# Image token mixing, attention, normalisation, expert-choice routing and expert feed-forward layers

A Trainium2 kernel in raw Bass, and a series of changes to it. Each change is traced through the code, then its result is given.

The first part is a software pipeline over 32 images: `steps` calls each engine's `emit` with images at fixed lags, so that at step t `a` is image t, `b` t − 1, `c` t − 2, `d` t − 3 and `m` t − 4. GpSimd builds columns, operators and normalisation factors, the tensor engine does the products and transposes in eight PSUM banks, VectorE does butterflies and statistics, and ScalarE does exponentials and PSUM copies. Most per-image buffers come in two or four copies chosen by `p` or `r`, and every order between engines is a counted semaphore wait. The sync engine stores the `Bs` and `Yp` rows of each image. The second part selects tokens per expert, gathers their rows, runs the two feed-forward layers in split precision and scatters the results back with accumulation.

## The inputs

The reference program's inputs, by name, type and shape:

~~~text
x: float32 [32, 256, 256, 1]
cls_tok: float32 [1, 1, 256]
L0_tok_Wa: float32 [1024, 1]
L0_tok_ba: float32 [1]
L0_tok_Wd1: float32 [3072, 3]
L0_tok_bd1: float32 [3]
L0_tok_Wd2: float32 [12288, 3]
L0_tok_bd2: float32 [3]
L0_tok_Wd3: float32 [49152, 3]
L0_tok_bd3: float32 [3]
L0_attn_R: float32 [256, 256]
L0_ffn_gate_w: float32 [8, 256]
L0_ffn_ln_gamma: float32 [256]
L0_ffn_ln_beta: float32 [256]
L0_ffn_fc1s: float32 [8, 1024, 256]
L0_ffn_b1s: float32 [8, 1024]
L0_ffn_fc2s: float32 [8, 256, 1024]
L0_ffn_b2s: float32 [8, 256]
~~~

## The kernel

This version passes the check below. Parts that the changes do not touch are left out, as marked.

~~~python
from contextlib import ExitStack
import concourse.bass as bass
from concourse import mybir
ALU = mybir.AluOpType
ACT = mybir.ActivationFunctionType
AX_X = mybir.AxisListType.X
F32 = mybir.dt.float32
F32R = mybir.dt.float32r
BF16 = mybir.dt.bfloat16
F16 = mybir.dt.float16
I32 = mybir.dt.int32
P = 128
NB = 32
HB = 16
NH = 2
D = 256
NT = 257
NE = 8
NF = 1024
KTOK = NB * NT // NE
NJ = 10
CG = 8
DG = D + NE
LEAF = 4
SLOTS = [P] * 8 + [KTOK - 8 * P]
CHUNKS = [(0, 3), (3, 6), (6, 9)]
TAIL_W = sum(SLOTS[6:])
EPS = 1e-5
MASKED = -1.0e9
PARTS = ((0, 0), (0, 1), (1, 0))
BITS = 26
EARLY = 28
CONST = {}
# ... lines 34 to 39 left out
NCONST = _at
def build_program(nc, x, cls_tok, Wa, ba, Wd1, bd1, Wd2, bd2, Wd3, bd3, R, gate_w, gate_wT, gamma, beta,
                  fc1T, b1, fc2T, b2, b2T, const, out, debug=None):
    ctx = ExitStack()
    with ctx:
        def sb(name, shape, dt=F32):
            return ctx.enter_context(nc.sbuf_tensor(name, shape, dt))
        def sem(name):
            return ctx.enter_context(nc.semaphore(name))
        rows = nc.dram_tensor("rows", [NB * NT, DG], F32).ap()
        out_rows = out.rearrange("b t d -> (b t) d")
        bank = [ctx.enter_context(nc.psum_tensor(f"bank{i}", [P, 512], F32)) for i in range(8)]
        Zb, Hb, Tb, Rb, Sb, Pb, Ab0, Ab1 = bank
        Ab = [Ab0, Ab1]
        LG = [Zb[0:CG * NJ, 0:HB * CG], Ab1[0:CG * NJ, 0:HB * CG]]
        ZP = Hb
        Lb = [bank[0], bank[1], bank[6]]
        RB = [{1: [bank[3 * h + k][:, 0:384] for k in range(3)], 3: [bank[3 * h + k][:, 384:480] for k in range(3)],
               2: [bank[6][:, 0:192], bank[6][:, 192:384], bank[7][:, 0:192]]} for h in range(NH)]
        RA = [bank[3 * h][:, 480:512] for h in range(NH)]
        C = sb("C", [P, NCONST])
        def cst(name):
            return C[:, CONST[name][0]:CONST[name][1]]
        ident = cst("ident")
# ... lines 64 to 72 left out
        GL = sb("GL", [P, NB, NH, NE])
        GM = sb("GM", [P, NB, NH, NE])
        sd0 = sb("sd0", [P, NB, NH])
        dm = sb("dm", [P, NB, NH])
        GV = sb("GV", [P, NH, 2, 4, NB])
        V = sb("V", [P, 2, NT])
# ... lines 79 to 84 left out
        TR = [sb(f"TR{i}", [P, 2]) for i in range(2)]
# ... lines 86 to 98 left out
        TB = sb("TB", [P, 2, NT + 3], BF16)
# ... lines 100 to 102 left out
        SM = sb("SM", [P, 9, 3])
# ... lines 104 to 119 left out
        def sb(name, shape, dt=F32):
            return phase.enter_context(nc.sbuf_tensor(name, shape, dt))
        BIG = sb("BIG", [P, NB * NH * D])
        XS = BIG[:, :].rearrange("p (h g b c) -> p h g b c", h=NH, b=NB, c=CG)
        ARENA = sb("ARENA", [P, 10816])
        a = [0]
        def cut(n):
            a[0] += n
            assert a[0] <= 10816, a[0]
            return ARENA[:, a[0] - n:a[0]]
        WP = cut(NH * D * NJ).rearrange("p (h c j) -> p h c j", h=NH, c=D)
# ... lines 131 to 139 left out
        OP = [cut(LEAF * P).rearrange("p (g m) -> p g m", g=LEAF) for _ in range(2)]
# ... lines 141 to 144 left out
        PTS = [cut(384) for _ in range(2)]
        U = [cut(NH * DG).rearrange("p (h c) -> p h c", h=NH) for _ in range(2)]
# ... lines 147 to 152 left out
        ET = [sb(f"ET{i}", [P, 2, NT]) for i in range(2)]
        GT = [sb(f"GT{i}", [P, 2, NE + NT]) for i in range(2)]
# ... lines 155 to 157 left out
        ST = [sb(f"ST{i}", [P, 16]) for i in range(2)]
# ... lines 159 to 164 left out
        OB = sb("OB", [P, NB, LEAF * CG])
        bw8 = sb("bw8", [CG * NJ, HB, LEAF * CG])
        TUG = sb("TUG", [P, NB, NH, NE])
        TEG = sb("TEG", [P, NB, NH, NE])
        TST = sb("TST", [P, NB + 4, 16])
        LM = sb("LM", [CG * NJ, NB, CG])
# ... lines 171 to 176 left out
        CX = sb("CX", [P, DG])
# ... lines 178 to 184 left out
        WH = [[ctx.enter_context(nc.sbuf_tensor(f"w{l}{'hl'[i]}{eh}", [P, k, n], F32R)) for i in range(2)]
              for l, k, n in ((1, 2, NF), (2, 8, D)) for eh in range(2)]
        w1s, w2s = WH[0:2], WH[2:4]
        hT = [[ctx.enter_context(nc.sbuf_tensor(f"h{'hl'[i]}{p}", [P, 8, 384], F32R)) for i in range(2)]
              for p in range(2)]
        raw = ctx.enter_context(nc.sbuf_tensor("raw", [P, 2 * NF], F32))
        yT = [[ctx.enter_context(nc.sbuf_tensor(f"y{'hl'[i]}{p}", [P, 2, 384], F32R)) for i in range(2)]
              for p in range(2)]
        oT = ctx.enter_context(nc.sbuf_tensor("oT", [P, 2, TAIL_W], F32))
        ob = [ctx.enter_context(nc.sbuf_tensor(f"ob{i}", [P, D], F32)) for i in range(3)]
        yg = [ctx.enter_context(nc.sbuf_tensor(f"yg{i}", [P, 9, DG], F32)) for i in range(2)]
# ... lines 196 to 202 left out
        def after(eng, name, count):
            if not isinstance(count, int) or count > 0:
                eng.wait_ge(s[name], count)
        def apart(eng):
            eng.nop(nofuse=True)
        LAG = 4
        UNROLL = 4
        W0, W1 = NE + 129, NE + NT
        KEYS = ((NE, W0), (W0 + NE, W0 + W1))
        class Step:
            def __init__(self, i, k):
                self.n, self.p, self.r = i * UNROLL + k, k % 2, k % 4
                self.h = i * (UNROLL // 2) + k // 2
                self.i, self.k = i, k
            def back(self, d):
                return Step(self.i, self.k - d)
        HEAD, TAIL = 8, 28
        def steps(eng, emit):
            def images(i, k, bounded):
                return [Step(i, k)] + [Step(i, k + d) if not bounded or 0 <= k + d < NB else None
                                       for d in range(1, -LAG - 1, -1)]
            for k in range(HEAD):
                emit(*images(0, k, True))
            with eng.Fori(HEAD // UNROLL, TAIL // UNROLL) as i:
                for k in range(UNROLL):
                    emit(*images(i, k, False))
            for k in range(TAIL, NB + LAG):
                emit(*images(0, k, True))
# ... lines 231 to 238 left out
        def place_bank(job, t):
            return bank[6 + t % 2] if isinstance(job.q, int) and job.q == 0 else bank[7]
        SLICES = range(NF // P)
        CUT = {3: (11, 22, 32, 42, 52, 62, 72, 72), 2: (10, 20, 30, 40, 48, 48, 48, 48)}
        TERMS = [(f, i, k) for f in SLICES for i, k in PARTS]
        OT_AT, OB_AT = (2, 4, 6), (3, 5, 7)
        TURN_AT, HIGH_AT, LOW_AT, BACK_AT = 3, 4, 5, 6
        WHIGH_AT = (1, 3)
        def flat(weights, half):
            return weights[:, :, :].rearrange("p a b -> p (a b)")[:, half * NF:(half + 1) * NF]
        def second(prev, f):
            cut = CUT[3 if prev.c < 2 else 2]
            return [(n // len(TERMS), n % len(TERMS)) for n in range(cut[f - 1] if f else 0, cut[f])]
        def ring(job, f):
            return (job.k * 8 + f) % 3
        def spread(tiles, at, steps_):
            return [tile for i, tile in enumerate(tiles) if (i + 1) * steps_ // (len(tiles) + 1) == at]
        def back_bank(t):
            return bank[4 + t % 2][:, 0:D] if t < 8 else bank[4][:, D:2 * D]
        def jobs(eng, emit):
            def one(el, k):
                if isinstance(el, int) and el == 0 and k < 3:
# ... lines 261 to 279 left out
        def _(sp):
# ... lines 281 to 286 left out
            XH = BIG[:, :].rearrange("p (h g m) -> p h g m", h=NH, g=D // CG)
# ... lines 288 to 310 left out
            rows_img = rows.rearrange("(b t) d -> b (t d)", b=NB)
            def emit(_t, _nxt, _a, _b, _c, _d, m):
                if m:
                    dst = out_img[bass.ds(m.n, 1), D:].rearrange("b (h p d) -> p (b h) d", h=NH, p=P)
                    sp.wait_ge(s["base"], m.n + 1)
                    sp.dma_start(dst, Bs[m.p][:, :, :]).then_inc(s[f"base_st{m.p}"], 16)
                    dst = rows_img[bass.ds(m.n, 1), DG:].rearrange("b (h p d) -> p (b h) d", h=NH, p=P)[:, :, 0:D]
                    sp.wait_ge(s["yp"], m.n + 1)
                    sp.dma_start(dst, Yp[m.p][:, :, :]).then_inc(s[f"yp_st{m.p}"], 16)
# ... lines 320 to 347 left out
        def _(po):
# ... lines 349 to 354 left out
            g.tensor_tensor(cst8[:, 3:4], cst8[:, 2:3], mhalf[:, 0:1], ALU.pow).then_inc(s["cls_p"], 1)
            def columns(m):
                after(po, "xc", m.n)
                after(po, "z_done", m.n - 1)
                xv = XS[:, :, :, bass.ds(m.n, 1), :].rearrange("p h g b c -> p h g (b c)")
                x0, x1 = xv[:, :, :, 0::2], xv[:, :, :, 1::2]
                dst = Xc[m.p]
                g.tensor_tensor(L1.rearrange("p h (g c) -> p h g c", c=CG // 2), x0, x1, ALU.add).then_inc(s["xc_l"], 1)
                g.tensor_tensor(dst[:, :, 128:256].rearrange("p h (g c) -> p h g c", c=CG // 2), x0, x1, ALU.subtract)
                po.wait_ge(s["xc_l"], m.n + 1)
                g.tensor_tensor(dst[:, :, 0:64], L1[:, :, 0::2], L1[:, :, 1::2], ALU.add)
                g.tensor_tensor(dst[:, :, 64:128], L1[:, :, 0::2], L1[:, :, 1::2], ALU.subtract).then_inc(s["xc"], 1)
            def operators(m):
                after(po, "z_done", m.n - 1)
                apart(po)
                blocks = OB[:, bass.ds(m.n, 1), :].rearrange("p b (g k) -> p (b g) k", g=LEAF)
                g.tensor_tensor(OP[m.p].rearrange("p g (r k) -> p g r k", k=CG),
                                blocks.unsqueeze(2).to_broadcast([P, LEAF, P // CG, CG]),
                                cst("blocks").rearrange("p (r k) -> p r k", k=CG).unsqueeze(1)
                                .to_broadcast([P, LEAF, P // CG, CG]), ALU.mult).then_inc(s["wide"], 1)
            def emit(t, nxt, _a, b, _c, d, m):
                st = ST[t.p]
                if d:
                    po.wait_ge(s["eg_ev"], d.n + 1)
                    apart(po)
                    g.tensor_copy(TEG[:, bass.ds(d.n, 1), :, :].rearrange("p b h e -> p (b h) e"), Ex[d.r][:, :, D:DG])\
                        .then_inc(s["teg"], 1)
                if m:
                    po.wait_ge(s["u"], m.n + 1)
                    apart(po)
                    g.tensor_copy(TUG[:, bass.ds(m.n, 1), :, :].rearrange("p b h e -> p (b h) e"), U[m.p][:, :, D:DG])\
                        .then_inc(s["tug"], 1)
                if b:
                    after(po, "hcE", b.n - 1)
                    po.wait_ge(s["st0"], b.n + 1)
                if m:
                    po.wait_ge(s["st1"], m.n + 1)
                apart(po)
                g.tensor_scalar(A6[:, 0:4], st[:, 1:8:2], EPS, None, ALU.add)
                g.tensor_scalar(nm[t.p][:, :], st[:, 0:8:2], -1.0, None, ALU.mult)
                g.tensor_scalar(A6[:, 4:6], st[:, 5:8:2], 1.0 + EPS, EPS * EPS, ALU.mult, ALU.add)\
                    .then_inc(s["var"], 1)
                po.wait_ge(s["var"], t.n + 1)
                g.tensor_tensor(st[:, 8:14], A6[:, :], mhalf[:, :], ALU.pow).then_inc(s["pow"], 1)
                po.wait_ge(s["pow"], t.n + 1)
                apart(po)
                g.tensor_tensor(N6[t.p][:, 0:4], st[:, 8:12], nm[t.p][:, :], ALU.mult)
                g.tensor_tensor(N6[t.p][:, 4:6], st[:, 12:14], nm[t.p][:, 2:4], ALU.mult)
                g.tensor_scalar(O1[t.p][:, :], st[:, 10:12], 1.0, None, ALU.add).then_inc(s["nrm"], 1)
                if nxt:
                    columns(nxt)
                    if isinstance(t.n, int) and t.n == HEAD - 1:
                        po.wait_ge(s["w8"], 2)
                    operators(nxt)
                g.tensor_copy(TST[:, bass.ds(t.n, 1), :].rearrange("p b k -> p (b k)"), st[:, :]).then_inc(s["tab"], 1)
                if isinstance(t.n, int) and t.n == 0:
                    po.wait_ge(s["cls_d"], 2)
                    g.tensor_tensor(cpw[:, 2:4], cpw[:, 0:2], mhalf[:, 0:2], ALU.pow).then_inc(s["cls_p"], 1)
                if isinstance(t.n, int) and t.n == 2:
                    for q in range(2, 4):
                        po.wait_ge(s[f"ld_x{q}"], 16)
            for q in range(2):
                po.wait_ge(s[f"ld_x{q}"], 16)
            columns(Step(0, 0))
            po.wait_ge(s["w8"], 1)
            operators(Step(0, 0))
            po.wait_ge(s["st_set"], 2)
            steps(po, emit)
            def low(eh, q, layer, half):
                hi, lo = (w1s, w2s)[layer][eh]
                po.wait_ge(s["whi"], (q * 2 + layer) * 2 + half + 1)
                rest = g.tensor_tensor(flat(lo, half), raw[:, half * NF:(half + 1) * NF], flat(hi, half), ALU.subtract)
                rest.then_inc(s[f"wlo{half}"], 1)
            for layer in range(2):
                for half in range(2):
                    low(0, 0, layer, half)
            tok = bass.IndirectOffsetOnAxis
            def gather(job, t):
                eh, m = job.eh, SLOTS[t]
                po.wait_ge(s["ixd"], job.q * 9 + t + 1)
                apart(po)
                g.indirect_dma_start(out=yg[eh][0:m, t, :], out_offset=None, in_=rows,
                                     in_offset=tok(ap=idx[eh][0:m, t:t + 1], axis=0))\
                    .then_inc(s[f"gat{eh}{t // 3}"], 16)
            def keep_index(job):
                eh = job.eh
                if not isinstance(job.q, int) or job.q > 1:
                    for r in range(3):
                        po.wait_ge(s[f"scat{r}"], (job.q - 1) * 48)
                apart(po)
                g.tensor_copy(sidx[eh][:, 0:8], idx[eh][:, 0:8])
                g.tensor_copy(sidx[eh][0:SLOTS[8], 8:9], idx[eh][0:SLOTS[8], 8:9]).then_inc(s["idc"], 1)
            def scatter(job, t):
                m = SLOTS[t]
                po.wait_ge(s["omul"], job.q * 9 + t + 1)
                if t == 0:
                    po.wait_ge(s["idc"], job.q + 1)
                    for r in range(3):
                        after(po, f"scat{r}", job.q * 48)
                apart(po)
                g.indirect_dma_start(out=out_rows, out_offset=tok(ap=sidx[job.eh][0:m, t:t + 1], axis=0),
                                     in_=ob[t % 3][0:m, :], in_offset=None, compute_op=ALU.add)\
# ... lines 457 to 464 left out
            keep_index(Job(0, 0))
            def emit(prev, cur, nxt, _tiles):
                split = nxt and cur.q_next and cur.c != 1
                far = Job(cur.el, cur.k + 2) if cur and (cur.q_next or cur.c == 0) else None
                if far and isinstance(far.q, int) and far.q == 0:
                    far = None
                tail = prev and prev.c == 2
                for u in range(3):
                    if prev and not tail:
                        scatter(prev, prev.t0 + u)
                    if far:
                        gather(far, far.t0 + u)
                    if split and u:
                        low(1 - cur.eh, cur.q + 1, cur.c // 2, u - 1)
                for u in range(3):
                    if tail:
                        scatter(prev, prev.t0 + u)
                if cur and cur.c == 1 and cur.q_next:
                    keep_index(Job(cur.el, cur.k + 2))
            jobs(po, emit)
        @block.scalar
        def _(act):
# ... lines 487 to 491 left out
            A = nc.scalar
            for h in range(NH):
                for n, levels in enumerate(((1, 3), (2,))):
                    act.wait_ge(s["rep"], 2 * h + n + 1)
                    for lv in levels:
                        last = A.activation(bsum[h][lv], RB[h][lv][1], ACT.Copy)
                    last.then_inc(s["wp_v"], 1)
            def mix_exp(i):
                act.wait_ge(s["z_c"], 3 * i + 3)
                A.activation(z2[:, i, 1:NJ], z2[:, i, 1:NJ], ACT.Exp)
                A.activation(z2[:, i, 0:1], zz[:, i, 0:1], ACT.Exp, scale=-1.0).then_inc(s["z_e"], 1)
            mix_exp(0)
            def mix_table(i):
                act.wait_ge(s["w8_mm"], i + 1)
                A.activation(OB[:, i * HB:(i + 1) * HB, :].rearrange("p b k -> p (b k)"), ZP[:, :], ACT.Copy)\
                    .then_inc(s["w8"], 1)
            mix_table(0)
            def base_rows(m, h):
                if h == 0:
                    after(act, f"base_st{m.p}", m.h * 16)
                half = A.activation(Bs[m.p][:, h, :], H1[m.p][:, h, :], ACT.Identity,
                                    bias=N6[m.p][:, 2 + h:3 + h], scale=O1[m.p][:, h:h + 1])
                if h == 1:
                    half.then_inc(s["base"], 1)
            def emit(t, _nxt, _a, b, c, d, m):
                if isinstance(t.n, int) and t.n == EARLY + 7:
                    act.wait_ge(s["gt_c"], 6)
                    A.activation(GM[:, 0:EARLY, :, :], GL[:, 0:EARLY, :, :], ACT.Tanh).then_inc(s["gt_t"], 1)
                if isinstance(t.n, int) and t.n == 2:
                    act.wait_ge(s["cls_d"], 3)
                    A.activation(cgl[:, :], cgl[:, :], ACT.Tanh).then_inc(s["cls_a"], 1)
                if isinstance(t.n, int) and t.n == 3:
                    act.wait_ge(s["lg_mm"], 2)
                    mix_exp(1)
                if d:
                    after(act, "pt", d.n - 1)
                    after(act, "u", d.n - 1)
                    after(act, "rv", d.n - 1)
                    act.wait_ge(s["nmax"], d.n + 1)
                    A.activation(Pr[d.p][:, 0:129], Sb[:, KEYS[0][0]:KEYS[0][1]], ACT.Exp, bias=nmx[d.p][:, 0:1],
                                 accum_out=rsm[d.p][:, 0:1])
                    A.activation(Pr[d.p][:, 129:386], Sb[:, KEYS[1][0]:KEYS[1][1]], ACT.Exp, bias=nmx[d.p][:, 1:2],
                                 accum_out=rsm[d.p][:, 1:2]).then_inc(s["pexp"], 1)
                old = t.back(LAG + 1) if not isinstance(t.n, int) or t.n > LAG else None
                if c:
                    after(act, "sm", c.n - 1)
                    act.wait_ge(s["et"], c.n + 1)
                    A.activation(ET[c.p][:, :, 1:NT], Tb[:, :].rearrange("p (c t) -> p c t", c=2), ACT.Copy)\
                        .then_inc(s["et_ev"], 1)
                if d:
                    after(act, "av", d.n - 1)
                    act.wait_ge(s["pt"], d.n + 1)
                    A.activation(PTS[d.p][:, :], Pb[:, 0:384], ACT.Copy).then_inc(s["pt_ev"], 1)
                if old:
                    for h in range(NH):
                        base_rows(old, h)
                if c:
                    act.wait_ge(s["er"], c.n + 1)
                    A.activation(GT[c.p][:, :, NE + 1:], Rb[:, :].rearrange("p (c t) -> p c t", c=2), ACT.Copy)\
                        .then_inc(s["er_ev"], 1)
                if b:
                    after(act, "av", b.n - 3)
                    act.wait_ge(s["nrm"], t.n + 1)
                    for h in range(NH):
                        last = A.activation(Ex[b.r][:, h, 0:D], hc[b.r][:, h, :], ACT.Identity,
                                            bias=N6[t.p][:, h:h + 1], scale=ST[t.p][:, 8 + h:9 + h])
                    last.then_inc(s["hcE"], 1)
                if m:
                    after(act, f"yp_st{m.p}", m.h * 16)
                    act.wait_ge(s["nrm"], t.n + 1)
                    for h in range(NH):
                        last = A.activation(Yp[m.p][:, h, :], H1[m.p][:, h, :], ACT.Identity,
                                            bias=N6[t.p][:, 4 + h:5 + h], scale=ST[t.p][:, 12 + h:13 + h])
                    last.then_inc(s["yp"], 1)
                if isinstance(t.n, int) and t.n == 4:
                    mix_table(1)
            steps(act, emit)
            for h in range(NH):
                base_rows(Step(0, NB - 1), h)
            act.wait_ge(s["pt"], NB)
            act.wait_ge(s["pt_ev"], NB)
            A.activation(halves, cst("halves"), ACT.Copy).then_inc(s["halves"], 1)
            def high(eh, q, layer, half):
                hi = (w1s, w2s)[layer][eh][0]
                act.wait_ge(s[f"wld{half}"], (q * 2 + layer + 1) * 16)
                A.activation(flat(hi, half), raw[:, half * NF:(half + 1) * NF], ACT.Copy).then_inc(s["whi"], 1)
            def high_rows(job):
                act.wait_ge(s["yr"], job.j + 1)
                after(act, "hmm", (job.j - 1) * 8)
                for d in range(2):
                    last = A.activation(yT[job.p][0][:, d, 0:job.w], bank[2 + d][:, 0:job.w], ACT.Copy)
                last.then_inc(s["yhi"], 1)
# ... lines 584 to 586 left out
            def hidden(cur, f):
# ... lines 588 to 591 left out
                A.activation(h[:, 0:cur.w], h[:, 0:cur.w], ACT.Gelu_apprx_tanh,
                             bias=b1s[:, bass.ds(cur.e, 1), f]).then_inc(s["hact"], 1)
                act.wait_ge(s["hact"], n)
                A.activation(hT[cur.p][0][:, f, 0:cur.w], h[:, 0:cur.w], ACT.Copy).then_inc(s["hhi"], 1)
            def weighed(prev, t):
                m = SLOTS[t]
# ... lines 598 to 605 left out
                A.activation(ob[t % 3][0:m, :], src, ACT.Copy,
                             scale=yg[prev.eh][0:m, t, bass.ds(prev.e + D, 1)]).then_inc(s["omul"], 1)
            def emit(prev, cur, nxt, _tiles):
                for f in SLICES:
                    if cur:
                        hidden(cur, f)
                    if cur and cur.q_next and cur.c != 1 and f in WHIGH_AT:
                        high(1 - cur.eh, cur.q + 1, cur.c // 2, WHIGH_AT.index(f))
                    if nxt and f == HIGH_AT:
                        high_rows(nxt)
                    if prev and prev.c < 2 and f in OB_AT:
                        weighed(prev, prev.t0 + OB_AT.index(f))
                    if prev and prev.c == 2 and f == BACK_AT:
                        for t in range(prev.t0, prev.t1):
                            weighed(prev, t)
# ... lines 621 to 628 left out
        def _(pe):
            T = nc.tensor
# ... lines 631 to 655 left out
            def logits(i, n0, n1):
                for n in range(n0, n1):
                    h, c = n // ng, n % ng
                    if c == 0:
                        pe.wait_ge(s["wp"], h + 1)
                        pe.wait_ge(s[f"ld_x{2 * i + h}"], 16)
                    last = T.matmul(LG[i], WP[:, h, c * CG:(c + 1) * CG, :].rearrange("p c j -> p (c j)"),
                                    XS[:, h, c, i * HB:(i + 1) * HB, :].rearrange("p b c -> p (b c)"),
                                    start=(n == 0), stop=(n == NH * ng - 1))
                if n1 == NH * ng:
                    last.then_inc(s["lg_mm"], 1)
            def mix_rows(i):
                after(pe, "w8", i)
                pe.wait_ge(s["lg_r"], i + 1)
                T.matmul(ZP[0:HB, 0:NJ], lgr[:, i * HB:(i + 1) * HB], cst("pick")[0:CG * NJ, :], start=True, stop=True)\
                    .then_inc(s["z_mm"], 1)
            def mix_turned(i):
                pe.wait_ge(s["bw_t"], i + 1)
                T.matmul(ZP[0:CG * NJ, 32:32 + HB], bw[:, i, :, :].rearrange("p j a -> p (j a)"), ident[0:HB, 0:HB],
                         start=True, stop=True).then_inc(s["z_mm"], 1)
            def mix_spread(i):
                pe.wait_ge(s["bw_c"], i + 1)
                T.matmul(ZP[:, :], cst("fold")[0:CG * NJ, :], bw8[:, :, :].rearrange("p b k -> p (b k)"),
                         start=True, stop=True).then_inc(s["w8_mm"], 1)
# ... lines 680 to 696 left out
            last.then_inc(s["g_cls"], 1)
            def keys(c, e):
                for j in range(2):
                    last = T.matmul(Rb[:, e * D:(e + 1) * D], Rw[:, j, e * P:(e + 1) * P], ET[c.p][:, j, 1:NT],
                                    start=(j == 0), stop=(j == 1))
                if e == 1:
                    last.then_inc(s["er"], 1)
            def emit(t, _nxt, a, _b, c, d, _m):
                early = isinstance(t.n, int) and t.n < 4
                if early and t.n == 3:
                    mix_rows(1)
                if c:
                    after(pe, "et_ev", c.n)
                    pe.wait_ge(s["hcE"], c.n + 1)
                    for j in range(2):
                        for h in range(NH):
                            last = T.transpose(Tb[:, j * D + h * P:j * D + (h + 1) * P],
                                               Ex[c.r][:, h, j * P:(j + 1) * P], ident)
                    last.then_inc(s["et"], 1)
                if a:
                    after(pe, "q", a.n)
                    pe.wait_ge(s["wide"], a.n + 1)
                    pe.wait_ge(s["xc"], a.n + 1)
                    X, Z = Xc[a.p], Zb[:, :].rearrange("p (h c) -> p h c", h=NH)
                    T.matmul(Z[:, :, 128:256], OP[a.p][:, 3, :], X[:, :, 128:256], start=True, stop=True)
                    T.matmul(Z[:, :, 64:128], OP[a.p][:, 2, :], X[:, :, 64:128], start=True, stop=True)
                    T.matmul(Z[:, :, 0:64], OP[a.p][:, 0, :], X[:, :, 0:64], start=True, stop=False)
                    T.matmul(Z[:, :, 0:64].rearrange("p h (c s) -> p h c s", s=2), OP[a.p][:, 1, :],
                             X[:, :, 0:64].rearrange("p h (c s) -> p h c s", s=2)[:, :, :, ::-1],
                             start=False, stop=True).then_inc(s["z_done"], 1)
                    if early and t.n < 2:
                        logits(1, (10, 24)[t.n], (24, 44)[t.n])
                    if early and t.n == 3:
                        mix_turned(1)
                if d:
                    after(pe, "pt_ev", d.n)
                    pe.wait_ge(s["eg_ev"], d.n + 1)
                    pe.wait_ge(s["pexp"], d.n + 1)
                    for q, c0 in enumerate((1, 130, 258)):
                        last = T.transpose(Pb[:, q * P:(q + 1) * P], Pr[d.p][:, c0:c0 + P], ident)
                    last.then_inc(s["pt"], 1)
                if c:
                    after(pe, "er_ev", c.n)
                    pe.wait_ge(s["et_ev"], c.n + 1)
                    for e in range(2):
                        keys(c, e)
                if early and t.n == 3:
                    mix_spread(1)
                    pe.wait_ge(s["lg_m"], 2)
                if d:
                    after(pe, "u", d.n)
                    pe.wait_ge(s["pt_ev"], d.n + 1)
                    T.matmul(Ab[0][:, 0:DG], PTS[d.p][:, 0:P], Ex[d.r][:, 0, :], start=True, stop=True)
                    T.matmul(Ab[1][:, 0:DG], PTS[d.p][:, P:2 * P], Ex[d.r][:, 0, :], start=True, stop=False)
                    T.matmul(Ab[1][:, 0:DG], PTS[d.p][:, 2 * P:3 * P], Ex[d.r][:, 1, :], start=False, stop=True)\
                        .then_inc(s["av"], 1)
                if c:
                    after(pe, "pexp", c.n)
                    pe.wait_ge(s["er_ev"], c.n + 1)
                    for h, (c0, w) in enumerate(((0, W0), (W0, W1))):
                        for j in range(2):
                            T.matmul(Sb[:, c0:c0 + w], ET[c.p][:, j, 1 + h * P:1 + (h + 1) * P], GT[c.p][:, j, 0:w],
                                     start=(j == 0), stop=False)
                        last = T.matmul(Sb[:, c0 + w - P:c0 + w], identb[:, :], causalb[:, :], start=False, stop=True)
                    last.then_inc(s["sm"], 1)
                if early and t.n == 2:
                    logits(1, 44, 64)
            steps(pe, emit)
            pe.wait_ge(s["vsp_t"], 2)
            for h in range(NH):
# ... lines 767 to 771 left out
            for n in range(BITS):
                for eh in range(2):
                    after(pe, f"t_tried{eh}", n - 1)
                    total = bank[1 + 2 * eh + n % 2][:, 0:1]
                    T.matmul(total, cst("same"), kcol[:, 0:1], start=True, stop=False)
                    pe.wait_ge(s[f"cn{eh}"], n + 1)
                    T.matmul(total, sameh[:, :], cnt[eh][:, :], start=False, stop=True).then_inc(s[f"thr{eh}"], 1)
# ... lines 779 to 781 left out
            T.matmul(bank[2][:, 0:2], cst("same"), cgt[:, :], start=True, stop=True)
            T.matmul(bank[3][:, 0:2], cst("before"), tot[:, :], start=True, stop=True).then_inc(s["tk_mm"], 1)
            pe.wait_ge(s["tk_c"], 2)
            T.matmul(bank[4][:, 0:2], cst("before"), tot[:, :], start=True, stop=True).then_inc(s["tk_mm"], 1)
            def place(job, t):
                n, m = job.q * 9 + t, SLOTS[t]
# ... lines 788 to 835 left out
            def tail_back(prev):
# ... lines 837 to 841 left out
                last.then_inc(s["obk"], 1)
            def emit(prev, cur, nxt, tiles):
                if cur:
                    if cur.c == 0:
                        for half in range(2):
                            pe.wait_ge(s[f"wlo{half}"], cur.q * 2 + 1)
                    pe.wait_ge(s["yt"], cur.j + 1)
                for f in SLICES:
                    if cur:
                        first(cur, f)
                    if prev:
                        if prev.c == 0 and f == 0:
                            for half in range(2):
                                pe.wait_ge(s[f"wlo{half}"], prev.q * 2 + 2)
                        for u, n in second(prev, f):
                            (token_term if prev.c < 2 else tail_term)(prev, u, n)
                        if prev.c == 2 and f == BACK_AT:
                            tail_back(prev)
                    if nxt and f == TURN_AT:
                        turn(nxt)
                    for tile in spread(tiles, f, 8):
                        place(*tile)
# ... lines 864 to 870 left out
        def _(dve):
# ... lines 872 to 875 left out
            v.memset(kcol[:, :], -8.0 * (KTOK - 0.5) / NB)
            v.tensor_copy(causalb[:, :], cst("causal")).then_inc(s["cvt"], 1)
            parts = [0]
            def weights_as_image(lv, h):
# ... lines 880 to 904 left out
            def link(ins):
                k[0] += 1
                ins.then_inc(s["cls_t2"], 1)
                dve.wait_ge(s["cls_t2"], k[0])
# ... lines 909 to 921 left out
            def cls_logits(e0, e1):
                for e in range(e0, e1):
                    link(v.tensor_tensor_reduce(out=junk[:, :], in0=ch[:, 0:D], in1=gwb[:, e, :], scale=1.0, scalar=0.0,
                                                op0=ALU.mult, op1=ALU.add, accum_out=ch[:, D + e:D + e + 1]))
# ... lines 926 to 958 left out
            def three(ap):
                return ap.rearrange("p (l j) -> p l j", j=3)
            def mix_in(i):
# ... lines 962 to 966 left out
                v.tensor_tensor(three(z2[:, i, 1:NJ]), three(zz[:, i, 1:NJ]),
                                mx3[:, i, :].unsqueeze(2).to_broadcast([HB, 3, 3]), ALU.subtract).then_inc(s["z_c"], 1)
            def mix_out(i):
                dve.wait_ge(s["z_e"], i + 1)
# ... lines 971 to 999 left out
            def col(b0, b1, c0, c1, step=1, late=LAG):
                return TST[:, late + b0:late + b1, c0:c1:step]
            def wide(ap, b0, b1):
                return ap.unsqueeze(3).to_broadcast([P, b1 - b0, NH, NE])
            def gate_terms(b0, b1, n):
                im = slice(b0, b1)
                v.tensor_scalar(sd0[:, im, :], col(b0, b1, 1, 4, 2, 1), EPS, None, ALU.add)
                v.tensor_tensor(dm[:, im, :], col(b0, b1, 0, 4, 2, 1), col(b0, b1, 4, 8, 2), ALU.subtract)
                v.tensor_tensor(GL[:, im, :, :], TUG[:, im, :, :], wide(col(b0, b1, 14, 16), b0, b1), ALU.mult)\
                    .then_inc(s["gt_c"], 1)
                dve.wait_ge(s["gt_c"], n + 1)
                v.tensor_tensor(sd0[:, im, :], sd0[:, im, :], col(b0, b1, 8, 10, 1, 1), ALU.mult).then_inc(s["gt_c"], 1)
                v.tensor_tensor(GM[:, im, :, :], wide(dm[:, im, :], b0, b1),
                                sg[:, :].unsqueeze(1).to_broadcast([P, (b1 - b0) * NH, NE])
                                .rearrange("p (b h) e -> p b h e", h=NH), ALU.mult)
                dve.wait_ge(s["gt_c"], n + 2)
                v.tensor_tensor(TEG[:, im, :, :], TEG[:, im, :, :], wide(sd0[:, im, :], b0, b1), ALU.mult)\
                    .then_inc(s["gt_c"], 1)
            def gate_sums(b0, b1, n):
                im = slice(b0, b1)
                dve.wait_ge(s["gt_c"], n + 3)
                v.tensor_tensor(GL[:, im, :, :], GL[:, im, :, :], TEG[:, im, :, :], ALU.add).then_inc(s["gt_c"], 1)
                dve.wait_ge(s["gt_c"], n + 4)
                v.tensor_tensor(GL[:, im, :, :], GL[:, im, :, :], GM[:, im, :, :], ALU.add).then_inc(s["gt_c"], 1)
            def gate_scaled(b0, b1, n):
                im = slice(b0, b1)
                dve.wait_ge(s["gt_c"], n + 5)
                v.tensor_tensor(GL[:, im, :, :], GL[:, im, :, :], wide(col(b0, b1, 10, 12), b0, b1), ALU.mult)\
                    .then_inc(s["gt_c"], 1)
            def gate_values(b0, b1, n):
                dve.wait_ge(s["gt_t"], n)
                for h in range(NH):
                    last = v.tensor_scalar(GV[:, h, :, :, b0:b1].rearrange("p a e b -> p (a e) b"),
                                           GM[:, b0:b1, h, :].rearrange("p b e -> p e b"), 1.0, 0.5, ALU.add, ALU.mult)
                last.then_inc(s["vsp_t"], 1)
            def emit(t, _nxt, a, b, c, d, m):
                st = ST[t.p]
                early = isinstance(t.n, int) and t.n < 5
                after(dve, "tab", t.n - 1)
                if early and t.n == 3:
                    logit_rows(1)
                    mix_in(1)
                if early and t.n == 0:
                    dve.wait_ge(s["g_cls"], 1)
                    for q in range(2):
                        last = v.tensor_copy(GT[q][:, :, NE], Rb[:, 0:2])
                    link(last)
                if isinstance(t.n, int) and t.n == EARLY + 5:
                    dve.wait_ge(s["tug"], EARLY)
                    dve.wait_ge(s["teg"], EARLY)
                    gate_terms(0, EARLY, 0)
                if isinstance(t.n, int) and t.n == EARLY + 6:
                    gate_sums(0, EARLY, 0)
                    gate_scaled(0, EARLY, 0)
                if isinstance(t.n, int) and t.n == EARLY + 7:
                    gate_values(0, EARLY, 1)
                if early and t.n == 3:
                    mix_out(1)
                if a:
                    dve.wait_ge(s["z_done"], a.n + 1)
                    Z = Zb[:, :].rearrange("p (h c) -> p h c", h=NH)
                    v.tensor_copy(I2[:, :, :], Z[:, :, 0:64]).then_inc(s["i4"], 1)
# ... lines 1062 to 1065 left out
                    v.tensor_tensor(hc[a.r][:, :, 0::2], I1[:, :, :], Z[:, :, 128:256], ALU.add)
                    v.tensor_tensor(hc[a.r][:, :, 1::2], I1[:, :, :], Z[:, :, 128:256], ALU.subtract).then_inc(s["q"], 1)
                    dve.wait_ge(s["q"], a.n + 1)
                    for h in range(NH):
                        last = v.bn_stats(bn0[:, h, :], hc[a.r][:, h, :])
                    last.then_inc(s["st0_b"], 1)
                    after(dve, "tab", t.n)
                    dve.wait_ge(s["st0_b"], a.n + 1)
                    apart(dve)
                    for h in range(NH):
                        last = v.bn_aggr(ST[1 - t.p][:, 2 * h:2 + 2 * h], bn0[:, h, :])
                    last.then_inc(s["st0"], 1)
                if d:
                    dve.wait_ge(s["pexp"], d.n + 1)
                    after(dve, "tab", t.n)
                    v.reciprocal(ST[1 - t.p][:, 14:16], rsm[d.p][:, :]).then_inc(s["rv"], 1)
                if early and t.n == 3:
                    mix_blocks(1)
                if d:
                    st_next = ST[1 - t.p]
                    dve.wait_ge(s["av"], d.n + 1)
                    for h in range(NH):
                        last = v.scalar_tensor_tensor(out=U[d.p][:, h, :], in0=CX[:, :],
                                                      scalar=Pr[d.p][:, 129 * h:129 * h + 1],
                                                      in1=Ab[h][:, 0:DG], op0=ALU.mult, op1=ALU.add)
# ... lines 1091 to 1099 left out
                if c:
                    dve.wait_ge(s["sm"], c.n + 1)
                    v.tensor_copy(Ex[c.r][:, :, D:DG],
                                  Sb[:, 0:NH * W0].rearrange("p (h e) -> p h e", h=NH)[:, :, 0:NE])\
# ... lines 1104 to 1137 left out
            def tried(n, eh):
                return TR[eh][:, 1:2] if n == BITS - 1 else Tc[n % 2][:, eh:eh + 1]
            def search_range(n, eh):
                after(dve, f"t_tried{eh}", n)
                base = Tv[:, eh:eh + 1] if n == BITS - 1 else tried(n, eh)
                v.tensor_scalar(TR[eh][:, :], halves[:, 2 * n:2 * n + 2], base, None, ALU.add)\
                    .then_inc(s[f"t_range{eh}"], 1)
# ... lines 1145 to 1198 left out
            link(last)
            v.tensor_copy(tot[:, :], sc[:, :, NT - 1]).then_inc(s["tk_c"], 1)
            v.tensor_tensor(TB[:, :, 0:NT], sc[:, :, :], ge[:, :, :], ALU.subtract)
            v.tensor_copy(TB[:, :, NT:NT + 1], cst("batch").unsqueeze(1).to_broadcast([P, 2, 1]))
# ... lines 1203 to 1222 left out
            def place(job, t):
# ... lines 1224 to 1230 left out
                B = place_bank(job, t)
                dve.wait_ge(s["smm"], n + 1)
                v.tensor_copy(SM[0:m, t, :], B[0:m, NT:NT + 3]).then_inc(s["row"], 1)
                dve.wait_ge(s["row"], r0 + 1)
                v.tensor_scalar(rk[0:m, t:t + 1], cst("slot")[0:m, t:t + 1], SM[0:m, t, 1:2], SM[0:m, t, 2:3],
# ... lines 1236 to 1259 left out
            def low_hidden(cur, f):
                dve.wait_ge(s["hhi"], cur.j * 8 + f + 1)
                v.tensor_tensor(hT[cur.p][1][:, f, 0:cur.w], Lb[ring(cur, f)][:, 0:cur.w],
                                hT[cur.p][0][:, f, 0:cur.w], ALU.subtract).then_inc(s["hlo"], 1)
# ... lines 1264 to 1274 left out
            def tail_bias(prev, d):
# ... lines 1276 to 1279 left out
                v.tensor_scalar(oT[:, d, :], bank[4 + d][:, 0:TAIL_W], b2c[:, bass.ds(prev.e, 1), d], None,
                                ALU.add).then_inc(s["oev"], 1)
            def emit(prev, cur, nxt, tiles):
                for f in SLICES:
                    if cur:
                        low_hidden(cur, f)
                    if prev and f in OT_AT:
                        u = OT_AT.index(f)
                        if prev.c < 2:
                            with_bias(prev, prev.t0 + u)
                        elif u < 2:
                            tail_bias(prev, u)
                    if nxt and f == TURN_AT:
                        scaled(nxt)
                    if nxt and f == LOW_AT:
                        low_rows(nxt)
                    for tile in spread(tiles, f, 8):
                        place(*tile)
# ... lines 1298 to 1313 left out
    def put(name, a):
        c[:a.shape[0], CONST[name][0]:CONST[name][1]] = a
# ... lines 1316 to 1368 left out
def kernel(x, cls_tok, L0_tok_Wa, L0_tok_ba, L0_tok_Wd1, L0_tok_bd1, L0_tok_Wd2, L0_tok_bd2, L0_tok_Wd3, L0_tok_bd3,
# ... lines 1370 to 1373 left out
    def lay(a, *shape):
        return np.ascontiguousarray(a).reshape(shape)
# ... lines 1376 to 1396 left out
    args = [nc.dram_tensor(f"in_{k}", a.shape, mybir.dt.from_np(a.dtype), kind="ExternalInput").ap()
            for k, a in arrays.items()]
    out = nc.dram_tensor("out_0", (NB, NT, D), F32, kind="ExternalOutput").ap()
# ... lines 1400 to 1403 left out
~~~

## The check

Each version is built for the chip and then run in the instruction-level simulator with its race detector on. The run must end, and the outputs must be finite and agree with the reference within bounds. A version can fail by a data race (a PSUM bank conflict among them), a semaphore race, a deadlock, NaN or inf, wrong values, a read of memory that it has not written, or a refusal by the build. The simulator fills memory that was never written with NaN and refuses most reads of bytes that still belong to an earlier tile.

## Change 1, to the kernel above

~~~diff
--- before.py
+++ after.py
@@ -728,6 +728,10 @@
                         logits(1, (10, 24)[t.n], (24, 44)[t.n])
                     if early and t.n == 3:
                         mix_turned(1)
+                if c:
+                    after(pe, "er_ev", c.n)
+                    pe.wait_ge(s["et_ev"], c.n + 1)
+                    keys(c, 0)
                 if d:
                     after(pe, "pt_ev", d.n)
                     pe.wait_ge(s["eg_ev"], d.n + 1)
~~~

The change adds, in the tensor engine's `emit`, a `keys(c, 0)` call with its `er_ev` and `et_ev` waits ahead of the `Pb` transposes, and leaves the later loop over both halves in place. Two things are to be checked: whether `et_ev` can reach `c.n + 1` before ScalarE needs the `pt` of that step, and whether `Rb[:, 0:D]` holds one complete product whenever `er` lets it be read.

ScalarE's `emit` issues the exponentials of `d`, then the `ET` copy of `c`, then the `PTS` copy, and only the last waits on `pt` at `d.n + 1`. The `ET` copy waits on `sm` at `c.n - 1`, raised two tensor-engine steps earlier, and on `et` at `c.n + 1`, raised by the transposes heading this step. The exponentials also gate the existing `pe.wait_ge(s["pexp"], d.n + 1)`, and before that wait the change adds, besides its own two waits, only half-0 matmuls, which raise no semaphore. At step 5, `et_ev` reaches 4 with `pt` still at 2.

Per image `keys(c, 0)` runs twice and `keys(c, 1)` once; `er` rises only under `if e == 1:`, on the last of six matmuls. `start=(j == 0)` makes the second pass over `Rb[:, 0:D]` overwrite, not add, from the same `ET[c.p]`. The Trainium skill's TensorE page says MATMULs complete in program order, so `er` at `c.n + 1`, which the `GT` copy awaits, covers all six. `after(pe, "er_ev", c.n)` keeps the first pass behind the previous image's copy. One complete product is read.

Verdict: it passes the check.

Result: the version passed the check.

## Change 2, on top of change 1

~~~diff
--- before.py
+++ after.py
@@ -403,9 +403,6 @@
                 g.tensor_scalar(O1[t.p][:, :], st[:, 10:12], 1.0, None, ALU.add).then_inc(s["nrm"], 1)
                 if nxt:
                     columns(nxt)
-                    if isinstance(t.n, int) and t.n == HEAD - 1:
-                        po.wait_ge(s["w8"], 2)
-                    operators(nxt)
                 g.tensor_copy(TST[:, bass.ds(t.n, 1), :].rearrange("p b k -> p (b k)"), st[:, :]).then_inc(s["tab"], 1)
                 if isinstance(t.n, int) and t.n == 0:
                     po.wait_ge(s["cls_d"], 2)
@@ -416,8 +413,6 @@
             for q in range(2):
                 po.wait_ge(s[f"ld_x{q}"], 16)
             columns(Step(0, 0))
-            po.wait_ge(s["w8"], 1)
-            operators(Step(0, 0))
             po.wait_ge(s["st_set"], 2)
             steps(po, emit)
             def low(eh, q, layer, half):
@@ -543,8 +538,7 @@
                     act.wait_ge(s["pt"], d.n + 1)
                     A.activation(PTS[d.p][:, :], Pb[:, 0:384], ACT.Copy).then_inc(s["pt_ev"], 1)
                 if old:
-                    for h in range(NH):
-                        base_rows(old, h)
+                    base_rows(old, 1)
                 if c:
                     act.wait_ge(s["er"], c.n + 1)
                     A.activation(GT[c.p][:, :, NE + 1:], Rb[:, :].rearrange("p (c t) -> p c t", c=2), ACT.Copy)\
@@ -740,10 +734,7 @@
                         last = T.transpose(Pb[:, q * P:(q + 1) * P], Pr[d.p][:, c0:c0 + P], ident)
                     last.then_inc(s["pt"], 1)
                 if c:
-                    after(pe, "er_ev", c.n)
-                    pe.wait_ge(s["et_ev"], c.n + 1)
-                    for e in range(2):
-                        keys(c, e)
+                    keys(c, 1)
                 if early and t.n == 3:
                     mix_spread(1)
                     pe.wait_ge(s["lg_m"], 2)
@@ -1036,7 +1027,17 @@
                     last = v.tensor_scalar(GV[:, h, :, :, b0:b1].rearrange("p a e b -> p (a e) b"),
                                            GM[:, b0:b1, h, :].rearrange("p b e -> p e b"), 1.0, 0.5, ALU.add, ALU.mult)
                 last.then_inc(s["vsp_t"], 1)
-            def emit(t, _nxt, a, b, c, d, m):
+            def operators(m):
+                after(dve, "z_done", m.n - 1)
+                apart(dve)
+                blocks = OB[:, bass.ds(m.n, 1), :].rearrange("p b (g k) -> p (b g) k", g=LEAF)
+                v.tensor_tensor(OP[m.p].rearrange("p g (r k) -> p g r k", k=CG),
+                                blocks.unsqueeze(2).to_broadcast([P, LEAF, P // CG, CG]),
+                                cst("blocks").rearrange("p (r k) -> p r k", k=CG).unsqueeze(1)
+                                .to_broadcast([P, LEAF, P // CG, CG]), ALU.mult).then_inc(s["wide"], 1)
+            dve.wait_ge(s["w8"], 1)
+            operators(Step(0, 0))
+            def emit(t, nxt, a, b, c, d, m):
                 st = ST[t.p]
                 early = isinstance(t.n, int) and t.n < 5
                 after(dve, "tab", t.n - 1)
@@ -1079,6 +1080,10 @@
                     for h in range(NH):
                         last = v.bn_aggr(ST[1 - t.p][:, 2 * h:2 + 2 * h], bn0[:, h, :])
                     last.then_inc(s["st0"], 1)
+                if nxt:
+                    if isinstance(t.n, int) and t.n == HEAD - 1:
+                        dve.wait_ge(s["w8"], 2)
+                    operators(nxt)
                 if d:
                     dve.wait_ge(s["pexp"], d.n + 1)
                     after(dve, "tab", t.n)
~~~

The change moves the `operators` calls from GpSimd to VectorE, leaves `keys(c, 1)` alone at the later place on the tensor engine, and replaces ScalarE's in-loop pair of `base_rows` calls by `base_rows(old, 1)`. Two things are to be checked: whether VectorE's waits on `w8` and `z_done` can always be met, and whether both halves of `Bs[m.p]` are written between its previous store and `base`.

VectorE now waits for `w8` at 1 before its steps. Step 0 already needed it: `z_done` at 1 needs `wide` at 1, hence `w8` at 1. In between, besides `operators(Step(0, 0))` itself, the printed code issues on VectorE only two `GT` copies, which raise `cls_t2`; neither `mix_table` nor `mix_spread` waits on that. `w8` at 2 is awaited in step 7, after `mix_blocks(1)` in step 3 and ScalarE's `mix_table(1)` in step 4. `operators(nxt)` wants `z_done` at `t.n`, and the same step has already passed `a.n + 1`. These waits can be met.

At step 5 `old` is image 0. `base_rows(old, 1)` writes `Bs[0][:, 1, :]` and raises `base` to 1. The only remaining call with `h` equal to 0 is for image 31, in `Bs[1]`. The sync engine passes `sp.wait_ge(s["base"], m.n + 1)` and stores `Bs[m.p][:, :, :]`, whose half 0 was never written.

The `base_st` wait stands under `if h == 0:`, so half 1 is overwritten without that wait. That needs image 2, two steps on; the unwritten half is read first.

Verdict: it reads memory that it has not written, or goes out of bounds.

Result: the version read memory that it had not written, or went out of bounds.

~~~text
RuntimeError: Attempt to read data for sbuf tensor Bs0 (id: 82) accessed memory that's partially uninitialized
~~~

## Change 3, on top of change 1

~~~diff
--- before.py
+++ after.py
@@ -364,14 +364,6 @@
                 po.wait_ge(s["xc_l"], m.n + 1)
                 g.tensor_tensor(dst[:, :, 0:64], L1[:, :, 0::2], L1[:, :, 1::2], ALU.add)
                 g.tensor_tensor(dst[:, :, 64:128], L1[:, :, 0::2], L1[:, :, 1::2], ALU.subtract).then_inc(s["xc"], 1)
-            def operators(m):
-                after(po, "z_done", m.n - 1)
-                apart(po)
-                blocks = OB[:, bass.ds(m.n, 1), :].rearrange("p b (g k) -> p (b g) k", g=LEAF)
-                g.tensor_tensor(OP[m.p].rearrange("p g (r k) -> p g r k", k=CG),
-                                blocks.unsqueeze(2).to_broadcast([P, LEAF, P // CG, CG]),
-                                cst("blocks").rearrange("p (r k) -> p r k", k=CG).unsqueeze(1)
-                                .to_broadcast([P, LEAF, P // CG, CG]), ALU.mult).then_inc(s["wide"], 1)
             def emit(t, nxt, _a, b, _c, d, m):
                 st = ST[t.p]
                 if d:
@@ -403,9 +395,6 @@
                 g.tensor_scalar(O1[t.p][:, :], st[:, 10:12], 1.0, None, ALU.add).then_inc(s["nrm"], 1)
                 if nxt:
                     columns(nxt)
-                    if isinstance(t.n, int) and t.n == HEAD - 1:
-                        po.wait_ge(s["w8"], 2)
-                    operators(nxt)
                 g.tensor_copy(TST[:, bass.ds(t.n, 1), :].rearrange("p b k -> p (b k)"), st[:, :]).then_inc(s["tab"], 1)
                 if isinstance(t.n, int) and t.n == 0:
                     po.wait_ge(s["cls_d"], 2)
@@ -416,8 +405,6 @@
             for q in range(2):
                 po.wait_ge(s[f"ld_x{q}"], 16)
             columns(Step(0, 0))
-            po.wait_ge(s["w8"], 1)
-            operators(Step(0, 0))
             po.wait_ge(s["st_set"], 2)
             steps(po, emit)
             def low(eh, q, layer, half):
@@ -523,6 +510,11 @@
                 if isinstance(t.n, int) and t.n == 3:
                     act.wait_ge(s["lg_mm"], 2)
                     mix_exp(1)
+                if c:
+                    after(act, "sm", c.n - 1)
+                    act.wait_ge(s["et"], c.n + 1)
+                    A.activation(ET[c.p][:, :, 1:NT], Tb[:, :].rearrange("p (c t) -> p c t", c=2), ACT.Copy)\
+                        .then_inc(s["et_ev"], 1)
                 if d:
                     after(act, "pt", d.n - 1)
                     after(act, "u", d.n - 1)
@@ -533,18 +525,14 @@
                     A.activation(Pr[d.p][:, 129:386], Sb[:, KEYS[1][0]:KEYS[1][1]], ACT.Exp, bias=nmx[d.p][:, 1:2],
                                  accum_out=rsm[d.p][:, 1:2]).then_inc(s["pexp"], 1)
                 old = t.back(LAG + 1) if not isinstance(t.n, int) or t.n > LAG else None
-                if c:
-                    after(act, "sm", c.n - 1)
-                    act.wait_ge(s["et"], c.n + 1)
-                    A.activation(ET[c.p][:, :, 1:NT], Tb[:, :].rearrange("p (c t) -> p c t", c=2), ACT.Copy)\
-                        .then_inc(s["et_ev"], 1)
+                if old:
+                    base_rows(old, 0)
                 if d:
                     after(act, "av", d.n - 1)
                     act.wait_ge(s["pt"], d.n + 1)
                     A.activation(PTS[d.p][:, :], Pb[:, 0:384], ACT.Copy).then_inc(s["pt_ev"], 1)
                 if old:
-                    for h in range(NH):
-                        base_rows(old, h)
+                    base_rows(old, 1)
                 if c:
                     act.wait_ge(s["er"], c.n + 1)
                     A.activation(GT[c.p][:, :, NE + 1:], Rb[:, :].rearrange("p (c t) -> p c t", c=2), ACT.Copy)\
@@ -740,10 +728,7 @@
                         last = T.transpose(Pb[:, q * P:(q + 1) * P], Pr[d.p][:, c0:c0 + P], ident)
                     last.then_inc(s["pt"], 1)
                 if c:
-                    after(pe, "er_ev", c.n)
-                    pe.wait_ge(s["et_ev"], c.n + 1)
-                    for e in range(2):
-                        keys(c, e)
+                    keys(c, 1)
                 if early and t.n == 3:
                     mix_spread(1)
                     pe.wait_ge(s["lg_m"], 2)
@@ -1036,7 +1021,17 @@
                     last = v.tensor_scalar(GV[:, h, :, :, b0:b1].rearrange("p a e b -> p (a e) b"),
                                            GM[:, b0:b1, h, :].rearrange("p b e -> p e b"), 1.0, 0.5, ALU.add, ALU.mult)
                 last.then_inc(s["vsp_t"], 1)
-            def emit(t, _nxt, a, b, c, d, m):
+            def operators(m):
+                after(dve, "z_done", m.n - 1)
+                apart(dve)
+                blocks = OB[:, bass.ds(m.n, 1), :].rearrange("p b (g k) -> p (b g) k", g=LEAF)
+                v.tensor_tensor(OP[m.p].rearrange("p g (r k) -> p g r k", k=CG),
+                                blocks.unsqueeze(2).to_broadcast([P, LEAF, P // CG, CG]),
+                                cst("blocks").rearrange("p (r k) -> p r k", k=CG).unsqueeze(1)
+                                .to_broadcast([P, LEAF, P // CG, CG]), ALU.mult).then_inc(s["wide"], 1)
+            dve.wait_ge(s["w8"], 1)
+            operators(Step(0, 0))
+            def emit(t, nxt, a, b, c, d, m):
                 st = ST[t.p]
                 early = isinstance(t.n, int) and t.n < 5
                 after(dve, "tab", t.n - 1)
@@ -1079,6 +1074,10 @@
                     for h in range(NH):
                         last = v.bn_aggr(ST[1 - t.p][:, 2 * h:2 + 2 * h], bn0[:, h, :])
                     last.then_inc(s["st0"], 1)
+                if nxt:
+                    if isinstance(t.n, int) and t.n == HEAD - 1:
+                        dve.wait_ge(s["w8"], 2)
+                    operators(nxt)
                 if d:
                     dve.wait_ge(s["pexp"], d.n + 1)
                     after(dve, "tab", t.n)
~~~

The change moves `operators` from GpSimd to VectorE, puts ScalarE's `ET` copy before the exponentials, splits the `base_rows` pair around the `PTS` copy, and leaves `keys(c, 1)` alone at the later place. Two things are to be checked: whether `OP[m.p]` is rewritten only after the matmuls that read it, and whether the `ET` copy's waits on `sm` and `et` can be met before that step's `pexp`.

`OP` has two buffers by parity, so `operators(nxt)` at step t rewrites the one image t − 1 used. Four matmuls read it, and `z_done` rises on the fourth; the Trainium skill's TensorE page says MATMULs complete in program order. The wait on `z_done` at `m.n - 1`, which is t, covers images 0 to t − 1, and the same VectorE step has already passed `dve.wait_ge(s["z_done"], a.n + 1)`. `wide` rises once for `Step(0, 0)` and 31 times for `nxt`, and image `a` waits for `a.n + 1`. No buffer is rewritten under its readers.

ScalarE now issues, ahead of the exponentials, the `ET` copy of image t − 2. Its `sm` wait at `c.n - 1` needs image t − 4, scored in the tensor engine's step t − 2. Its `et` wait needs the transposes heading step t, which wait for `hcE` at `c.n + 1` and `et_ev` at `c.n`, both raised in ScalarE's step t − 1. The tensor engine asks for this step's `pexp` only after those transposes and `keys(c, 0)`. The chain runs one way, so both waits are met.

Verdict: it passes the check.

Result: the version passed the check.

## Change 4, on top of change 3

~~~diff
--- before.py
+++ after.py
@@ -728,7 +728,10 @@
                         last = T.transpose(Pb[:, q * P:(q + 1) * P], Pr[d.p][:, c0:c0 + P], ident)
                     last.then_inc(s["pt"], 1)
                 if c:
-                    keys(c, 1)
+                    after(pe, "er_ev", c.n)
+                    pe.wait_ge(s["et_ev"], c.n + 1)
+                    for e in range(2):
+                        keys(c, e)
                 if early and t.n == 3:
                     mix_spread(1)
                     pe.wait_ge(s["lg_m"], 2)
~~~

The change replaces the lone later `keys(c, 1)` on the tensor engine by the `er_ev` and `et_ev` waits and a loop over both halves, with the earlier `keys(c, 0)` kept. Two things are to be checked: whether `Rb[:, 0:D]` holds one complete product when `er` is raised and is not read before that, and whether the waits on `er_ev` and `et_ev` can be met where they now stand.

Each `keys` call is two matmuls, so an image now gets six: half 0, then after the `Pb` transposes half 0 again and half 1. `er` rises only under `if e == 1:`, on the sixth, once per image. `start=(j == 0)` makes the second pass over `Rb[:, 0:D]` overwrite the first. Its input is unchanged, because the next `ET` copy into that buffer, for image `c.n + 2`, waits on `sm` at `c.n + 1`. Half 1's opening matmul shares the bank, but the Trainium skill's PSUM page says such a start clears written bits, not data, and half 0's group is finished. The `GT` copy waits on `er` at `c.n + 1`, so it reads one complete product.

The tensor engine passed `er_ev` at `c.n` and `et_ev` at `c.n + 1` before the earlier `keys(c, 0)` of this step, and both counts only rise. The first comes from ScalarE's previous step. The second comes from the `ET` copy, which stands before the exponentials in ScalarE's step and itself waits on `sm` at `c.n - 1` and the `et` just raised. The repeated waits pass at once.

Verdict: it passes the check.

Result: the version passed the check.
